# A change to a kernel

A Trainium2 kernel in raw Bass. Each change is traced through the code before it is run; then its result is given, and at the end why.

## The inputs

From the reference program:

~~~python
kernel_name = 'mk_gnn_resnorm_d2_gnn_r32_d7b6f4'
~~~

The reference program's inputs, by name, type and shape:

~~~text
x: float32 [3125, 64]
src: int32 [100000]
dst: int32 [100000]
edge_attr_16: float32 [100000, 16]
L0_gnn_W_att: float32 [64, 16]
L0_gnn_W_i: float32 [64, 64]
L0_gnn_b_i: float32 [64]
L0_gnn_W_j: float32 [64, 64]
L0_gnn_b_j: float32 [64]
L0_gnn_W_v: float32 [64, 64]
L0_gnn_b_v: float32 [64]
L0_gnn_res_dense_W: float32 [3, 64, 64]
L0_gnn_res_dense_b: float32 [3, 64]
L0_gnn_res_res_W: float32 [3, 64, 64]
L0_gnn_res_res_b: float32 [3, 64]
L0_gnn_gate: float32 [64]
L1_gnn_l1_wq: float32 [64, 128]
L1_gnn_l1_bq: float32 [128]
L1_gnn_l1_wk: float32 [64, 128]
L1_gnn_l1_bk: float32 [128]
L1_gnn_l1_wv: float32 [64, 128]
L1_gnn_l1_bv: float32 [128]
L1_gnn_l1_ws: float32 [64, 64]
L1_gnn_l1_bs: float32 [64]
L1_gnn_l2_wq: float32 [64, 128]
L1_gnn_l2_bq: float32 [128]
L1_gnn_l2_wk: float32 [64, 128]
L1_gnn_l2_bk: float32 [128]
L1_gnn_l2_wv: float32 [64, 128]
L1_gnn_l2_bv: float32 [128]
L1_gnn_l2_ws: float32 [64, 64]
L1_gnn_l2_bs: float32 [64]
~~~

## The kernel

This version passes the check below. Parts that the changes do not touch are left out, as marked.

~~~python
from contextlib import ExitStack
import concourse.bass as bass
from concourse import mybir
N = 3125
E = 100000
F = 64
R = 16
P = 125
NT = N // P
EJ = E // P
G = 8
NG = EJ // G
# ... lines 13 to 24 stand in the diff
HEADS = 2
EXP_LN_SET = 6
VW = F + 1
ATT = NC * NT
def build(nc, x, src, dst, edge_attr, W_att, W_i, b_i, W_j, b_j, W_v, b_v, rd_W, rd_b, rr_W, rr_b, gate,
# ... lines 30 to 33 left out
    ALU = mybir.AluOpType
    ACT = mybir.ActivationFunctionType
    AX = mybir.AxisListType.X
    layers = [(wq1, bq1, wk1, bk1, wv1, bv1, ws1, bs1), (wq2, bq2, wk2, bk2, wv2, bv2, ws2, bs2)]
# ... lines 38 to 44 stand in the diff
        def sb(name, cols, dt=f32):
            return ctx.enter_context(nc.sbuf_tensor(name, [128, cols], dt))
        sems = {}
        def sem(name):
# ... lines 49 to 55 stand in the diff
        SKt = sb("skip_nodes", NT * F)
        hTt = sb("h_features", ND)
# ... lines 58 to 64 stand in the diff
        qct = sb("q_chunk", D)
        WL = sb("layer_weights", 2 * (128 + 128 + 192))
        BC = sb("bias_columns", 12)
        ident = sb("identity", 128)
        identh = sb("identity16", 128, f16)
        small = sb("small", 192)
        halfc = sb("half_column", 1)
        kh = sb("keys16", 2 * G, f16)
        PS = ctx.enter_context(nc.psum_tensor("PS", [128, 8, 512], f32))
        def grid(t, a, off=0, b=None, parts=128):
            return t[0:parts, off:off + a * b].rearrange("p (a b) -> p a b", b=b)
        X = Xt[0:P, :].rearrange("p (j h f) -> p j h f", h=2, f=F)
        X1 = grid(X1t, NT, 0, F, P)
        H = grid(Ht, NT, 0, F, P)
        SK = grid(SKt, NT, 0, F, P)
        BD = grid(SKt, 9, 0, 128)
        BDraw = grid(T, 9, 0, 128)
        xT2 = O1t[:, 0:HC]
        M = kTt[:, 0:HC]
        Z = qTt[:, 0:HC]
        LG = Vt[:, 0:HC]
        XA = hTt[:, 0:HC]
# ... lines 87 to 93 stand in the diff
            return at[0] - n
        o = take(EJ)
        src_i = T[0:P, o:o + EJ].bitcast(i32)
        o = take(EJ)
        dst_i = T[0:P, o:o + EJ].bitcast(i32)
        SelS = grid(T, G, take(G * P), P, P)
        SelD = grid(T, G, take(G * P), P, P)
        SelP = grid(T, G, take(G * P), P, P)
        tmpP = grid(T, G, take(G * P), P, P)
        tmpS = grid(T, G, take(G * P), P, P)
        gx = [T[0:P, o:o + G * F] for o in (take(G * F), take(G * F))]
        msg = grid(T, G, take(G * F), F, P)
        cm = [T[0:P, o:o + G * F] for o in (take(G * F), take(G * F))]
        f8 = [T[0:P, o:o + G * R] for o in (take(G * R), take(G * R))]
        o = take(P)
        fT = T[:, o:o + P]
        o = take(G * F)
        Wblk = T[:, o:o + G * F]
        o = take(P)
        low = T[0:P, o:o + P]
        o = take(R)
# ... lines 115 to 125 stand in the diff
        sidx = [col(G).bitcast(i32) for _ in range(2)]
        cidx = [col(G).bitcast(i32) for _ in range(2)]
        cnt = [col(G) for _ in range(2)]
        trash_i = col(2).bitcast(i32)
        trash = col(2)
# ... lines 131 to 147 stand in the diff
        lnsum, lnvar = T[0:P, 9000:9000 + NT], T[0:P, 9100:9100 + NT]
        lnsq = grid(T, NT, 10000, F, P)
        def wq_(l):
            return WL[0:F + 1, l * 448:l * 448 + 128]
        def wk_(l):
            return WL[0:F + 1, l * 448 + 128:l * 448 + 256]
        def wv_(l):
            return WL[0:F + 1, l * 448 + 256:l * 448 + 448]
        pairs = [PS[:, 0:3, 0:500], PS[:, 3:4, 0:P]]
        block_at = [PS[:, j // 4, (j % 4) * P:(j % 4 + 1) * P] for j in range(HALF)]
        node_at = [PS[0:P, j // 4, (j % 4) * 128:(j % 4 + 1) * 128] for j in range(HALF)]
        lin5 = PS[:, 0:5, 0:LC]
        def five(v):
            return v.rearrange("p (a b) -> p a b", a=5)
# ... lines 162 to 168 stand in the diff
            for h in range(2):
                q = slice(64 * h, 64 * h + 64)
                for i, w in enumerate((W_i, W_j, W_v)):
                    sp.dma_start(BDraw[q, i, q], w).then_inc(sem("weights_loaded"), 16)
                for i, w in ((3, rd_W), (6, rr_W)):
                    sp.dma_start(BDraw[q, i:i + 3, q], w.rearrange("k g f -> g k f")).then_inc(sem("weights_loaded"), 16)
                for i, b in enumerate((b_i, b_j, b_v, gate)):
                    sp.dma_start(BC[q, i:i + 1], b.rearrange("(f o) -> f o", o=1)).then_inc(sem("weights_loaded"), 16)
                for i, b in ((4, rd_b), (7, rr_b)):
                    sp.dma_start(BC[q, i:i + 3], b.rearrange("k f -> f k")).then_inc(sem("weights_loaded"), 16)
            sp.dma_start(Watt, W_att).then_inc(sem("watt_loaded"), 16)
            sp.dma_start(src_i, src.rearrange("(p j) -> p j", p=P)).then_inc(sem("edges_loaded"), 16)
            sp.dma_start(dst_i, dst.rearrange("(p j) -> p j", p=P)).then_inc(sem("edges_loaded"), 16)
            for l, (wq, bq, wk, bk, wv, bv, ws, bs) in enumerate(layers):
                for w, b, dest in ((wq, bq, wq_(l)), (wk, bk, wk_(l)), (wv, bv, wv_(l)[:, 0:128]), (ws, bs, wv_(l)[:, 128:192])):
                    sp.dma_start(dest[0:F, :], w).then_inc(sem("layer_weights"), 16)
                    sp.dma_start(dest[F:F + 1, :], b.rearrange("(o f) -> o f", o=1)).then_inc(sem("layer_weights"), 16)
            sp.wait_ge(sem("fills_set"), 2)
            for u in range(ACCS):
                sp.dma_start(acc_dram[u].rearrange("(p t) f -> p (t f)", p=P), zero_tile).then_inc(sem("sums_cleared"), 16)
            for t in range(NT):
# ... lines 190 to 196 stand in the diff
                sp.dma_start(Wblk[R * j:R * j + R, F * j:F * j + F], WattT).then_inc(sem("wblk_ready"), 16)
            fe = edge_attr.rearrange("(p j) r -> p (j r)", p=P)
            def load_f(g, u, first):
                if not first:
                    sp.wait_ge(sem("fT_in_psum"), g - 1)
                sp.dma_start(f8[u], fe[:, bass.ds(g * (G * R), G * R)]).then_inc(sem(f"f_loaded{u}"), 16)
            for u in range(2):
                load_f(u, u, True)
            with sp.Fori(1, NG // 2) as k:
                for u in range(2):
# ... lines 207 to 228 stand in the diff
            nc.gpsimd.memset(BDraw, 0.0).then_inc(sem("bd_zeroed"), 1)
            nc.gpsimd.memset(ident[:, :], 0.0).then_inc(sem("ident_zeroed"), 1)
            pool.wait_ge(sem("ident_zeroed"), 1)
            nc.gpsimd.affine_select(out=ident[:, :], in_=ident[:, :], compare_op=ALU.not_equal, fill=1.0, base=0,
                                    pattern=[[-1, 128]], channel_multiplier=1).then_inc(sem("ident_ready"), 1)
            nc.gpsimd.memset(zero_tile, 0.0).then_inc(sem("fills_set"), 1)
            nc.gpsimd.memset(cfill, -0.5).then_inc(sem("fills_set"), 1)
# ... lines 236 to 240 left out
            nc.gpsimd.iota(trash_i[:, 0:1], pattern=[[0, 1]], base=N, channel_multiplier=1).then_inc(sem("trash_iota"), 1)
            nc.gpsimd.iota(trash_i[:, 1:2], pattern=[[0, 1]], base=N * ND, channel_multiplier=1).then_inc(sem("trash_iota"), 1)
            def settled():
                pool.sem_inc(sem("pool_waited"), 1)
# ... lines 245 to 259 left out
            def group(g, u, gathers, scatters):
# ... lines 261 to 265 left out
                settled()
# ... lines 267 to 271 left out
            pool.wait_ge(sem("xj_stored"), 16)
# ... lines 273 to 278 left out
            with pool.Fori(2, NG // 2) as k:
                for u in range(2):
                    group(2 * k + u, u, True, True)
# ... lines 282 to 296 stand in the diff
            def load_exp_ln():
                act.add_instruction(mybir.InstLoadActFuncSet(name=nc.get_next_instruction_name(), engine=mybir.EngineType.Activation, act_func_set_id=EXP_LN_SET, ins=[], outs=[]))
            load_exp_ln()
            def ssp(z):
# ... lines 301 to 305 left out
                nc.scalar.activation(LG, LG, ACT.Exp, scale=-1.0).then_inc(sem("ssp_exp"), 1)
                act.wait_ge(sem("ssp_exp"), k + 1)
                nc.scalar.activation(LG, LG, ACT.Ln, scale=0.5, bias=halfc[:, :]).then_inc(sem("ssp_ln"), 1)
# ... lines 309 to 315 left out
            nc.scalar.activation(xT2[:, 0:1500].rearrange("p (a b) -> p a b", a=3), pairs[0], ACT.Copy).then_inc(sem("xT_copied"), 1)
            nc.scalar.activation(xT2[:, 1500:HC].rearrange("p (a b) -> p a b", a=1), pairs[1], ACT.Copy).then_inc(sem("xT_copied"), 1)
# ... lines 318 to 321 left out
            nc.scalar.activation(BD[:, 0:8, :].rearrange("p (a b) c -> p a (b c)", a=2), PS[:, 4:6, :], ACT.Copy).then_inc(sem("bd_ready"), 1)
            nc.scalar.activation(BD[:, 8, :], PS[:, 6, 0:128], ACT.Copy).then_inc(sem("bd_ready"), 1)
            act.wait_ge(sem("watt_in_psum"), 1)
            nc.scalar.activation(WattT, PS[0:R, 7, 0:F], ACT.Copy).then_inc(sem("wattT_copied"), 1)
# ... lines 326 to 328 left out
            for h in range(2):
                nc.scalar.activation(XJn[:, HALF * h:HALF * h + 12, :].rearrange("p (a b) f -> p a b f", a=3),
                                     PS[0:P, 0:3, :].rearrange("p a (b h f) -> p a b h f", h=2, f=F)[:, :, :, h, :],
                                     ACT.Copy).then_inc(sem("xj_part"), 1)
                nc.scalar.activation(XJn[:, HALF * h + 12, :], PS[0:P, 3, F * h:F * h + F], ACT.Copy).then_inc(sem("xj_part"), 1)
            act.wait_ge(sem("xj_part"), 4)
            act.sem_inc(sem("xj_nodes"), 1)
            lin_bias(0)
            ssp(Z)
            def edge_group(g, u, first):
                act.wait_ge(sem("fT_in_psum"), g + 1)
                act.wait_ge(sem("g_in_psum"), g)
                nc.scalar.activation(fT, PS[:, 4, 0:P], ACT.Copy).then_inc(sem("fT_copied"), 1)
# ... lines 342 to 345 left out
                nc.scalar.activation(cm[u], PS[0:P, 6, :], ACT.Copy).then_inc(sem("combined"), 1)
# ... lines 347 to 359 left out
            for h in range(2):
                nc.scalar.activation(H[:, HALF * h:HALF * h + 12, :].rearrange("p (a b) f -> p a b f", a=3),
                                     PS[0:P, 0:3, :].rearrange("p a (b h f) -> p a b h f", h=2, f=F)[:, :, :, h, :],
                                     ACT.Copy).then_inc(sem("y_nodes"), 1)
            nc.scalar.activation(H[:, 12, :], PS[0:P, 3, 0:F], ACT.Copy).then_inc(sem("y_nodes"), 1)
            def ln_act(k):
                act.wait_ge(sem("ln_centered"), k + 1)
                nc.scalar.activation(lnsq, H, ACT.Square).then_inc(sem("ln_squared"), 1)
                act.wait_ge(sem("ln_var"), k + 1)
                nc.scalar.activation(lnvar, lnvar, ACT.Sqrt).then_inc(sem("ln_std"), 1)
# ... lines 370 to 430 stand in the diff
            ssp_n, lin_n = [0], [0]
            def ssp(z, dest):
                ssp_n[0] += 1
                dve.wait_ge(sem("ssp_ln"), ssp_n[0])
                nc.vector.scalar_tensor_tensor(dest, z, 0.0, LG, ALU.max, ALU.add).then_inc(sem("ssp_done"), 1)
            chain = [0]
            def link(ins):
                chain[0] += 1
                ins.then_inc(sem("vector_chain"), 1)
# ... lines 440 to 443 left out
            nc.vector.tensor_copy(identh[:, :], ident[:, :]).then_inc(sem("ident16_ready"), 1)
# ... lines 445 to 448 left out
            def stage(g, u):
                sl = bass.ds(g * G, G)
                nc.vector.tensor_copy(srcf, src_i[:, sl]).then_inc(sem("keys_copied"), 1)
                nc.vector.tensor_copy(dstf, dst_i[:, sl]).then_inc(sem("keys_copied"), 1)
                nc.vector.tensor_copy(dcur[u], dst_i[:, sl]).then_inc(sem("keys_copied"), 1)
                nc.vector.tensor_scalar(srch, src_i[:, sl], float(-(N // 2)), None, ALU.add).then_inc(sem("keys_copied"), 1)
                nc.vector.tensor_scalar(dsth, dst_i[:, sl], float(-(N // 2)), None, ALU.add).then_inc(sem("keys_copied"), 1)
                dve.wait_ge(sem("keys_copied"), 5 * g + 5)
                dve.sem_inc(sem("staged"), 1)
            def compute(g, u, k, first, last):
# ... lines 459 to 467 left out
                nc.vector.tensor_tensor(SelP, SelS, SelD, ALU.mult).then_inc(sem("pairs"), 1)
                lowb = low.unsqueeze(1).to_broadcast([P, G, P])
                nc.vector.tensor_tensor(tmpS, SelS, lowb, ALU.mult).then_inc(sem("before_s"), 1)
                dve.wait_ge(sem("pairs"), g + 1)
                nc.vector.tensor_tensor(tmpP, SelP, lowb, ALU.mult).then_inc(sem("before_p"), 1)
# ... lines 473 to 476 left out
                nc.vector.tensor_reduce(cnt[u], SelP, AX, ALU.add).then_inc(sem("counted"), 1)
                dve.wait_ge(sem("before_s"), g + 1)
                nc.vector.tensor_reduce(preS, tmpS, AX, ALU.add).then_inc(sem("earlier"), 1)
                dve.wait_ge(sem("before_p"), g + 1)
                nc.vector.tensor_reduce(preP, tmpP, AX, ALU.add).then_inc(sem("earlier"), 1)
                nc.vector.scalar_tensor_tensor(base, srcf, float(ND), dstf, ALU.mult, ALU.add).then_inc(sem("cells"), 1)
                nc.vector.tensor_scalar(tS, srcf, -1.0, trash[:, 0:1], ALU.mult, ALU.add).then_inc(sem("to_trash"), 1)
                dve.wait_ge(sem("cells"), g + 1)
                nc.vector.tensor_scalar(tC, base, -1.0, trash[:, 1:2], ALU.mult, ALU.add).then_inc(sem("to_trash"), 1)
                dve.wait_ge(sem("to_trash"), 2 * g + 2)
                dve.wait_ge(sem("earlier"), 2 * g + 2)
                nc.vector.scalar_tensor_tensor(tS, preS, 0.0, tS, ALU.is_gt, ALU.mult).then_inc(sem("moved"), 1)
                nc.vector.scalar_tensor_tensor(tC, preP, 0.0, tC, ALU.is_gt, ALU.mult).then_inc(sem("moved"), 1)
# ... lines 490 to 494 left out
                dve.sem_inc(sem("indexed"), 1)
# ... lines 496 to 499 left out
                nc.vector.tensor_tensor(msg.rearrange("p a b -> p (a b)"), gx[u], PS[0:P, 5, :], ALU.mult).then_inc(sem("messages"), 1)
# ... lines 501 to 514 left out
            for u in range(1, ACCS - 1):
                dve.wait_ge(sem(f"sums_loaded{u}"), 16)
                link(nc.vector.tensor_tensor(ACC[0], ACC[0], ACC[u], ALU.add))
            dve.wait_ge(sem(f"sums_loaded{ACCS - 1}"), 16)
            nc.vector.tensor_tensor(AGG[:, :, 0, :], ACC[0][:, 0:HALF, :], ACC[ACCS - 1][:, 0:HALF, :], ALU.add).then_inc(sem("pad_zeroed"), 1)
            nc.vector.tensor_tensor(AGG[:, 0:NT - HALF, 1, :], ACC[0][:, HALF:NT, :], ACC[ACCS - 1][:, HALF:NT, :], ALU.add).then_inc(sem("pad_zeroed"), 1)
            dve.wait_ge(sem("pad_zeroed"), 4)
            dve.sem_inc(sem("sums_ready"), 1)
            dve.wait_ge(sem("sum_blocks"), 1)
            nc.vector.tensor_tensor(M[:, 0:1500].rearrange("p (a b) -> p a b", a=3), M[:, 0:1500].rearrange("p (a b) -> p a b", a=3),
                                    pairs[0], ALU.add).then_inc(sem("m_part"), 1)
            nc.vector.tensor_tensor(M[:, 1500:HC], M[:, 1500:HC], PS[:, 3, 0:P], ALU.add).then_inc(sem("m_part"), 1)
            dve.wait_ge(sem("m_part"), 2)
            dve.sem_inc(sem("m_updated"), 1)
            lin_n[0] = 2
            for k in range(3):
# ... lines 531 to 533 left out
                nc.vector.scalar_tensor_tensor(five(M), lin5, BC[:, 7 + k:8 + k], five(M), ALU.add, ALU.add).then_inc(sem("res_added"), 1)
                dve.wait_ge(sem("res_added"), k + 1)
                dve.sem_inc(sem("lin_used"), 1)
                dve.sem_inc(sem("m_updated"), 1)
            ssp(M, XA)
            dve.wait_ge(sem("lin_used"), 9)
            link(nc.vector.scalar_tensor_tensor(Z, xT2, BC[:, 3:4], Z, ALU.mult, ALU.add))
            nc.vector.tensor_tensor(Z, Z, xT2, ALU.add).then_inc(sem("y_ready"), 1)
            def layernorm(k, dest):
                link(nc.vector.tensor_reduce(lnsum, H, AX, ALU.add))
                link(nc.vector.tensor_scalar(lnsum, lnsum, 1.0 / F, None, ALU.mult))
                nc.vector.tensor_tensor(H, H, lnsum.unsqueeze(2).to_broadcast([P, NT, F]), ALU.subtract).then_inc(sem("ln_centered"), 1)
                dve.wait_ge(sem("ln_squared"), k + 1)
                link(nc.vector.tensor_reduce(lnvar, lnsq, AX, ALU.add))
                nc.vector.tensor_scalar(lnvar, lnvar, 1.0 / F, 1e-5, ALU.mult, ALU.add).then_inc(sem("ln_var"), 1)
                dve.wait_ge(sem("ln_std"), k + 1)
                link(nc.vector.reciprocal(lnvar, lnvar))
                return nc.vector.tensor_tensor(dest, H, lnvar.unsqueeze(2).to_broadcast([P, NT, F]), ALU.mult)
# ... lines 552 to 559 stand in the diff
                    nc.vector.memset(V[:, :, h, F:F + 1], 1.0).then_inc(sem("ones_set"), 1)
                for b in range(13):
                    n = min(2, NT - 2 * b)
                    dve.wait_ge(sem("v_in_psum"), 13 * l + b + 1)
                    pv = PS[0:P, 2 + b % 4, 0:n * 192].rearrange("p (t c) -> p t c", t=n)
# ... lines 565 to 612 stand in the diff
                                             rec.rearrange("p t h -> p (t h)").unsqueeze(2).to_broadcast([P, NT * HEADS, F]), ALU.mult))
                link(nc.vector.tensor_tensor(H, att4[:, :, 0, :], att4[:, :, 1, :], ALU.add))
                ins = nc.vector.scalar_tensor_tensor(H, H, 0.5, SK, ALU.mult, ALU.add)
                if l == 0:
                    link(ins)
                    dve.sem_inc(sem("h_ready"), 1)
                else:
                    link(ins)
            link(nc.vector.tensor_tensor(H, H, X1, ALU.add))
            layernorm(1, H).then_inc(sem("result_ready"), 1)
        @block.tensor
        def _(pe):
            lin_n = [0]
            def lin(w, v):
                pe.wait_ge(sem("lin_used"), lin_n[0])
                lin_n[0] += 1
                for a in range(5):
                    ins = nc.tensor.matmul(PS[:, a, 0:LC], BD[:, w, :], v[:, a * LC:(a + 1) * LC], start=True, stop=True)
                ins.then_inc(sem("lin_done"), 1)
# ... lines 632 to 634 left out
            def to_features(a, name):
                for j in range(HALF):
                    ins = nc.tensor.transpose(block_at[j], a[:, j, :, :].rearrange("p h f -> p (h f)"), ident[0:P, 0:P])
                ins.then_inc(sem(name), 1)
            def to_nodes(a, name):
                for j in range(HALF):
                    ins = nc.tensor.transpose(node_at[j], a[:, j * P:(j + 1) * P], ident[:, :])
                ins.then_inc(sem(name), 1)
            to_features(X, "x_blocks")
            pe.wait_ge(sem("weights_loaded"), 16 * 22)
            for i in range(9):
                ins = nc.tensor.transpose(PS[:, 4 + i // 4, (i % 4) * 128:(i % 4 + 1) * 128], BDraw[:, i, :], ident[:, :])
            ins.then_inc(sem("bd_in_psum"), 1)
            pe.wait_ge(sem("watt_loaded"), 16)
            nc.tensor.transpose(PS[0:R, 7, 0:F], Watt, ident[0:F, 0:F]).then_inc(sem("watt_in_psum"), 1)
# ... lines 650 to 659 left out
            def edge_group(g, u, k):
                pe.wait_ge(sem("staged"), g + 1)
                pe.wait_ge(sem("matched"), 4 * g)
                for key, bank in ((srch, 0), (dsth, 2)):
                    for s in range(G):
                        ins = nc.tensor.matmul(PS[0:P, bank + s // 4, (s % 4) * P:(s % 4 + 1) * P],
                                               key[:, s:s + 1].to_broadcast([P, P]), identh[0:P, 0:P], start=True, stop=True)
                ins.then_inc(sem("keys_in_psum"), 1)
                pe.wait_ge(sem(f"f_loaded{u}"), 16 * (k + 1))
                pe.wait_ge(sem("fT_copied"), g)
                nc.tensor.transpose(PS[:, 4, 0:P], f8[u], ident[0:P, 0:P]).then_inc(sem("fT_in_psum"), 1)
# ... lines 671 to 676 left out
                for s in range(G):
                    ins = nc.tensor.matmul(PS[0:P, 6, s * F:(s + 1) * F], SelS[:, s, :], msg[:, s, :], start=True, stop=True)
                ins.then_inc(sem("comb_in_psum"), 1)
# ... lines 680 to 697 left out
            for l in range(2):
                Hin = X1 if l == 0 else H
                pe.wait_ge(sem("h_ready"), l + 1)
                for b in range(7):
                    n = min(4, NT - 4 * b)
                    for t in range(n):
# ... lines 704 to 783 stand in the diff
    import numpy as _np
    import concourse.bacc as _bacc
    from concourse import mybir as _mybir
# ... lines 787 to 789 left out
    for name in _INS:
        a = _np.ascontiguousarray(inputs[name])
        arrays[f"in_{name}_dram"] = a
        args.append(nc.dram_tensor(f"in_{name}_dram", a.shape, _mybir.dt.from_np(a.dtype), kind="ExternalInput").ap())
    for i, (shape, dtype) in enumerate(_OUTS):
        dt = _mybir.dt.from_np(_np.dtype(dtype))
        args.append(nc.dram_tensor(f"out_{i}_dram", shape, dt, kind="ExternalOutput").ap())
# ... lines 797 to 799 left out
~~~

## The check

Each version is built for the chip and then run in the instruction-level simulator with its race detector on. The run must end, and the outputs must be finite and agree with the reference within bounds. A version can fail by a data race, a semaphore race, a deadlock, NaN or inf, wrong values, a read of memory that it has not written, or a refusal by the build. The simulator fills memory that was never written with NaN and refuses most reads of bytes that still belong to an earlier tile.

## Change 1, to the kernel above

~~~diff
--- before.py
+++ after.py
@@ -13,12 +13,13 @@
 HALF = (NT + 1) // 2
 HC = HALF * P
 LC = HC // 5
-D = 450
-NC = -(-N // D)
+BLK = 2
+D = BLK * P
+NC = -(-NT // BLK)
 ND = NC * D
-DP = D // NT
-DB = D // 5
+QC = ND // 10
 RING = 5
+LAG = 4
 ACCS = G
 BIG = 1e30
 FLOOR = -1e20
@@ -38,7 +39,8 @@
     xj_dram = nc.dram_tensor("xj_rows", [N, F], f32, kind="Internal").ap()
     acc_dram = [nc.dram_tensor(f"message_sums{u}", [N + P, F], f32, kind="Internal").ap() for u in range(ACCS)]
     cnt_dram = nc.dram_tensor("edge_counts", [N * ND + P, 1], f32, kind="Internal").ap()
-    cnt_rows = cnt_dram[0:N * ND, :].rearrange("(p t d) o -> p t (d o)", p=P, t=NT)
+    cnt_rows = cnt_dram[0:N * ND, :].rearrange("(t p d) o -> p t (d o)", p=P, t=NT)
+    log_dram = nc.dram_tensor("log_counts", [NT, P, ND], f32, kind="Internal").ap()
     ctx = ExitStack()
     with ctx:
         ctx.enter_context(nc.allow_non_contiguous_dma(reason="short bias columns"))
@@ -49,7 +51,7 @@
             if name not in sems:
                 sems[name] = ctx.enter_context(nc.semaphore(name))
             return sems[name]
-        T = sb("scores", NT * HEADS * D)
+        T = sb("scores", 2 * NT * HEADS * D)
         Xt = sb("x_nodes", (NT + 1) * F)
         X1t = sb("x1_nodes", NT * F)
         Ht = sb("h_nodes", NT * F)
@@ -58,7 +60,7 @@
         qTt = sb("q_features", ND)
         kTt = sb("k_features", ND)
         Vt = sb("v_nodes", NT * HEADS * VW)
-        O1t = sb("attended1", ND)
+        O1t = sb("attended", NC * BLK * HEADS * VW)
         Rt = sb("running_max", HEADS * D)
         MBt = sb("max_of_targets", HEADS * D)
         CL = sb("counts_and_logs", 2 * RING * D)
@@ -87,7 +89,7 @@
         XJ = T[:, 1200:1200 + HC]
         XJn = grid(T, NT + 1, 3000, F, P)
         zero_tile = T[0:P, 5000:5000 + 26 * F]
-        cfill = CL[0:P, 0:ND]
+        cfill = T[0:P, 21000:21000 + ND]
         at = [7000]
         def take(n):
             at[0] += n
@@ -115,11 +117,11 @@
         Watt = T[0:F, o:o + R]
         o = take(F)
         WattT = T[0:R, o:o + F]
-        assert at[0] <= NT * HEADS * D
+        assert at[0] <= 21000
         sc = [0]
         def col(n, parts=P):
             sc[0] += n
-            assert sc[0] <= 192
+            assert sc[0] <= 160
             return small[0:parts, sc[0] - n:sc[0]]
         srcf, dstf, tS, tC, base, sumC, preS, preP = (col(G) for _ in range(8))
         dcur = [col(G).bitcast(i32) for _ in range(2)]
@@ -131,17 +133,17 @@
         srch, dsth = kh[0:P, 0:G], kh[0:P, G:2 * G]
         ACC = [grid(T, NT, u * NT * F, F, P) for u in range(ACCS)]
         AGG = X
-        Tt = T[0:P, :].rearrange("p (i h d) -> p i h d", i=NT, h=HEADS)
+        Tt = T[0:P, :].rearrange("p (b i h d) -> p b i h d", b=2, i=NT, h=HEADS)
         RM = Rt[0:P, :].rearrange("p (h d) -> p h d", h=HEADS)
         MB = MBt[0:P, :].rearrange("p (h d) -> p h d", h=HEADS)
         Cb = [CL[0:P, r * D:(r + 1) * D] for r in range(RING)]
         Lb = [CL[0:P, (RING + r) * D:(RING + r + 1) * D] for r in range(RING)]
         hT = hTt[0:F + 1, :]
-        qT, kT, qc = qTt[:, :], kTt[:, :].rearrange("c (t p) -> c t p", t=NT), qct[:, :]
+        qT, kT, qc = qTt[:, :], kTt[:, :], qct[:, :]
         V = Vt[0:P, :].rearrange("p (t h c) -> p t h c", t=NT, h=HEADS)
-        OT = [hTt[0:VW, :], O1t[0:VW, :]]
-        mrow = small[0:DB, 160:170]
-        NDn = T[0:P, 0:NT * HEADS * VW].rearrange("p (t h c) -> p t h c", t=NT, h=HEADS)
+        AO = O1t[0:P, :]
+        mrow = small[0:P, 160:160 + BLK * HEADS]
+        NDn = AO[:, 0:NT * HEADS * VW].rearrange("p (t h c) -> p t h c", t=NT, h=HEADS)
         rec = T[0:P, 4000:4000 + NT * HEADS].rearrange("p (t h) -> p t h", t=NT)
         att = grid(T, NT * HEADS, 5000, F, P)
         att4 = T[0:P, 5000:5000 + NT * HEADS * F].rearrange("p (t h c) -> p t h c", t=NT, h=HEADS)
@@ -162,7 +164,7 @@
         block = ctx.enter_context(nc.Block())
         @block.sync
         def _(sp):
-            xv = x.rearrange("(p t) f -> p t f", p=P)
+            xv = x.rearrange("(t p) f -> p t f", p=P)
             sp.dma_start(X[:, :, 0, :], xv[:, 0:HALF, :]).then_inc(sem("x_loaded"), 16)
             sp.dma_start(X[:, 0:NT - HALF, 1, :], xv[:, HALF:NT, :]).then_inc(sem("x_loaded"), 16)
             sp.wait_ge(sem("bd_zeroed"), 1)
@@ -190,7 +192,7 @@
                 sp.dma_start(cnt_rows[:, t, :], cfill).then_inc(sem("counts_cleared"), 16)
             sp.dma_start(cnt_dram[N * ND:N * ND + P, :], cfill[:, 0:1]).then_inc(sem("counts_cleared"), 16)
             sp.wait_ge(sem("xj_nodes"), 1)
-            sp.dma_start(xj_dram.rearrange("(p t) f -> p t f", p=P), XJn[:, 0:NT, :]).then_inc(sem("xj_stored"), 16)
+            sp.dma_start(xj_dram.rearrange("(t p) f -> p t f", p=P), XJn[:, 0:NT, :]).then_inc(sem("xj_stored"), 16)
             sp.wait_ge(sem("wblk_zeroed"), 1)
             sp.wait_ge(sem("wattT_copied"), 1)
             for j in range(G):
@@ -207,22 +209,40 @@
                     load_f(2 * k + u, u, False)
             for u in range(ACCS):
                 sp.wait_ge(sem(f"sum_added{u}"), 16 * NG)
-                sp.dma_start(ACC[u], acc_dram[u][0:N, :].rearrange("(p t) f -> p t f", p=P)).then_inc(sem(f"sums_loaded{u}"), 16)
+                sp.dma_start(ACC[u], acc_dram[u][0:N, :].rearrange("(t p) f -> p t f", p=P)).then_inc(sem(f"sums_loaded{u}"), 16)
             sp.wait_ge(sem("count_added"), 16 * EJ)
             for l in range(2):
-                def load_c(c, i, first):
+                if l:
+                    for r in range(RING):
+                        sp.wait_ge(sem(f"log_stored{r}"), 16 * ATT // RING)
+                def settled():
+                    sp.sem_inc(sem("sync_waited"), 1)
+                def load(c, i):
                     n = l * ATT + c * NT + i
                     r = i % RING
-                    if not first:
-                        sp.wait_ge(sem("log_ready"), n - RING + 1)
-                    sp.dma_start(Cb[r], cnt_rows[:, i, bass.ds(c * D, D)]).then_inc(sem(f"count_loaded{r}"), 16)
-                for i in range(NT):
-                    load_c(0, i, l == 0 and i < RING)
+                    if not (isinstance(n, int) and n < RING):
+                        sp.wait_ge(sem("scored"), n - RING + 1)
+                        if l == 0:
+                            sp.wait_ge(sem(f"log_stored{r}"), 16 * (NT // RING) * c + 16 * (i // RING))
+                        settled()
+                    src_rows = log_dram.rearrange("t p d -> p t d") if l else cnt_rows
+                    sp.dma_start(Cb[r], src_rows[:, i, bass.ds(c * D, D)]).then_inc(sem(f"count_loaded{r}"), 16)
+                def store(c, i):
+                    n = l * ATT + c * NT + i
+                    sp.wait_ge(sem("masked"), n + 1)
+                    settled()
+                    sp.dma_start(log_dram[i, :, bass.ds(c * D, D)], Cb[i % RING]).then_inc(sem(f"log_stored{i % RING}"), 16)
+                def chunk(c):
+                    for i in range(NT + 3):
+                        if i < NT:
+                            load(c, i)
+                        if l == 0 and i >= 3:
+                            store(c, i - 3)
+                chunk(0)
                 with sp.Fori(1, NC) as c:
-                    for i in range(NT):
-                        load_c(c, i, False)
+                    chunk(c)
             sp.wait_ge(sem("result_ready"), 1)
-            sp.dma_start(out.rearrange("(p t) f -> p t f", p=P), H).then_inc(sem("stored"), 16)
+            sp.dma_start(out.rearrange("(t p) f -> p t f", p=P), H).then_inc(sem("stored"), 16)
             sp.wait_ge(sem("stored"), 16)
         @block.gpsimd
         def _(pool):
@@ -282,15 +302,16 @@
             for u in range(2):
                 group(NG + u, u, False, True)
             for l in range(2):
-                def shift(c, i):
+                def shift(c, b, i):
                     if i == 0:
                         pool.wait_ge(sem("max_spread"), l * NC + c + 1)
-                    nc.gpsimd.tensor_tensor(Tt[:, i], Tt[:, i], MB, ALU.subtract).then_inc(sem("shifted"), 1)
-                with pool.Fori(1, NC) as c:
-                    for i in range(NT):
-                        shift(c - 1, i)
+                    nc.gpsimd.tensor_tensor(Tt[:, b, i], Tt[:, b, i], MB, ALU.subtract).then_inc(sem("shifted"), 1)
+                with pool.Fori(0, NC // 2) as k:
+                    for b in range(2):
+                        for i in range(NT):
+                            shift(2 * k + b, b, i)
                 for i in range(NT):
-                    shift(NC - 1, i)
+                    shift(NC - 1, 0, i)
         @block.scalar
         def _(act):
             ssp_n, lin_n = [0], [0]
@@ -370,61 +391,58 @@
             ln_act(0)
             load_exp_ln()
             for l in range(2):
-                hv = hT[0:F, 0:N].rearrange("c (p t) -> c t p", t=NT)
                 act.wait_ge(sem("hT_cleared"), l + 1)
                 for b in range(7):
                     n = min(4, NT - 4 * b)
                     act.wait_ge(sem("h_block"), 7 * l + b + 1)
-                    nc.scalar.activation(hv[:, 4 * b:4 * b + n, :],
-                                         PS[0:F, b, 0:n * P].rearrange("c (t p) -> c t p", t=n), ACT.Copy
+                    nc.scalar.activation(hT[0:F, 4 * b * P:(4 * b + n) * P], PS[0:F, b, 0:n * P], ACT.Copy
                                          ).then_inc(sem("hT_copied"), 1)
-                for c in range(NC):
-                    act.wait_ge(sem("qk_in_psum"), 2 * NC * l + 2 * c + 1)
-                    nc.scalar.activation(qT[:, c * D:(c + 1) * D], PS[:, 0, 0:D], ACT.Copy, scale=0.125).then_inc(sem("qk_copied"), 1)
-                    act.wait_ge(sem("qk_in_psum"), 2 * NC * l + 2 * c + 2)
-                    nc.scalar.activation(kT[:, :, c * DP:(c + 1) * DP], PS[:, 1, 0:D].rearrange("c (p t) -> c t p", t=NT), ACT.Copy
-                                         ).then_inc(sem("qk_copied"), 1)
+                for c in range(10):
+                    act.wait_ge(sem("qk_in_psum"), 20 * l + 2 * c + 1)
+                    nc.scalar.activation(qT[:, c * QC:(c + 1) * QC], PS[:, 0, 0:QC], ACT.Copy, scale=0.125).then_inc(sem("qk_copied"), 1)
+                    act.wait_ge(sem("qk_in_psum"), 20 * l + 2 * c + 2)
+                    nc.scalar.activation(kT[:, c * QC:(c + 1) * QC], PS[:, 1, 0:QC], ACT.Copy).then_inc(sem("qk_copied"), 1)
                 def logs(c, i):
-                    n = l * ATT + c * NT + i
-                    act.wait_ge(sem(f"count_loaded{i % RING}"), 16 * (NT // RING) * c + 16 * (l * ATT // RING + i // RING + 1))
+                    n = c * NT + i
+                    act.wait_ge(sem(f"count_loaded{i % RING}"), 16 * (NT // RING) * c + 16 * (i // RING + 1))
                     if not (isinstance(n, int) and n < RING):
-                        act.wait_ge(sem("log_ready"), n - RING + 1)
+                        act.wait_ge(sem("masked"), n - RING + 1)
                     nc.scalar.activation(Lb[i % RING], Cb[i % RING], ACT.Abs).then_inc(sem("magnitude"), 1)
                     act.wait_ge(sem("magnitude"), n + 1)
                     nc.scalar.activation(Lb[i % RING], Lb[i % RING], ACT.Ln, bias=halfc[0:P, :]).then_inc(sem("logged"), 1)
-                def exps(c, i):
+                def exps(c, b, i):
                     n = l * ATT + c * NT + i
                     act.wait_ge(sem("shifted"), n + 1)
-                    nc.scalar.activation(Tt[:, i], Tt[:, i], ACT.Exp).then_inc(sem("weighed"), 1)
-                def stage(c, first, last):
+                    nc.scalar.activation(Tt[:, b, i], Tt[:, b, i], ACT.Exp).then_inc(sem("weighed"), 1)
+                def stage(c, b, first, last):
                     if not last:
-                        act.wait_ge(sem("scores_in_psum"), l * ATT + c * NT)
+                        if not (isinstance(c, int) and l == 0 and c == 0):
+                            act.wait_ge(sem("scores_in_psum"), l * ATT + c * NT)
                         if isinstance(c, int) and c == 0:
-                            act.wait_ge(sem("qk_copied"), 2 * NC * (l + 1))
+                            act.wait_ge(sem("qk_copied"), 20 * (l + 1))
                         nc.scalar.activation(qc, qT[:, bass.ds(c * D, D)], ACT.Copy).then_inc(sem("qc_ready"), 1)
+                    if not last and l == 0:
+                        for i in range(LAG):
+                            logs(c, i)
+                    if not first:
+                        act.wait_ge(sem("max_in_psum"), l * NC + c)
+                        nc.scalar.activation(MB, PS[0:P, 7, 0:HEADS * D].rearrange("p (h d) -> p h d", h=HEADS), ACT.Copy).then_inc(sem("max_spread"), 1)
                     for i in range(NT):
-                        if not last:
-                            logs(c, i)
                         if not first:
-                            exps(c - 1, i)
-                    if not last:
-                        act.wait_ge(sem("max_in_psum"), l * NC + c + 1)
-                        act.wait_ge(sem("shifted"), l * ATT + c * NT)
-                        nc.scalar.activation(MB, PS[0:P, 6:8, 0:D], ACT.Copy).then_inc(sem("max_spread"), 1)
+                            exps(c - 1, 1 - b, i)
+                        if not last and l == 0 and i + LAG < NT:
+                            logs(c, i + LAG)
                     if not first:
                         act.wait_ge(sem("weighted_sums"), l * ATT + c * NT)
-                        for h in range(HEADS):
-                            nc.scalar.activation(OT[h][:, bass.ds((c - 1) * D, D)], PS[0:VW, 4 + h, 0:D], ACT.Copy
-                                                 ).then_inc(sem("attended"), 1)
-                stage(0, True, False)
-                with act.Fori(1, NC) as c:
-                    stage(c, False, False)
-                stage(NC, False, True)
-                for b in range(9):
-                    n = min(3, NT - 3 * b)
-                    act.wait_ge(sem("att_block"), 9 * l + b + 1)
-                    nc.scalar.activation(NDn[:, 3 * b:3 * b + n].rearrange("p t h c -> p (t h c)"), PS[0:P, b % 8, 0:n * HEADS * VW], ACT.Copy
-                                         ).then_inc(sem("att_copied"), 1)
+                        nc.scalar.activation(AO[:, bass.ds((c - 1) * (BLK * HEADS * VW), BLK * HEADS * VW)],
+                                             PS[0:P, 6 - b, 0:BLK * HEADS * VW], ACT.Copy).then_inc(sem("attended"), 1)
+                if l == 0:
+                    act.sem_inc(sem("attended"), 2)
+                stage(0, 0, True, False)
+                with act.Fori(0, NC // 2) as k:
+                    stage(2 * k + 1, 1, False, False)
+                    stage(2 * k + 2, 0, False, False)
+                stage(NC, 1, False, True)
             ln_act(1)
         @block.vector
         def _(dve):
@@ -552,8 +570,6 @@
             dve.wait_ge(sem("y_nodes"), 3)
             layernorm(0, X1).then_inc(sem("h_ready"), 1)
             for l in range(2):
-                if l:
-                    dve.wait_ge(sem("att_block"), 9 * l)
                 link(nc.vector.memset(hTt[0:F + 1, :], 0.0))
                 nc.vector.memset(hTt[F:F + 1, :], 1.0).then_inc(sem("hT_cleared"), 1)
                 for h in range(HEADS):
@@ -565,48 +581,48 @@
                     for h in range(HEADS):
                         nc.vector.tensor_copy(V[:, 2 * b:2 * b + n, h, 0:F], pv[:, :, F * h:F * h + F]).then_inc(sem("v_copied"), 1)
                     nc.vector.tensor_copy(SK[:, 2 * b:2 * b + n, :], pv[:, :, 128:192]).then_inc(sem("v_copied"), 1)
-                def running(c, i):
+                def log_mask(c, i):
+                    dve.wait_ge(sem("logged"), c * NT + i + 1)
+                    nc.vector.scalar_tensor_tensor(Cb[i % RING], Cb[i % RING], BIG, Lb[i % RING], ALU.mult, ALU.min
+                                                   ).then_inc(sem("masked"), 1)
+                def score(c, b, i):
                     n = l * ATT + c * NT + i
+                    if l == 0:
+                        dve.wait_ge(sem("masked"), n + 1)
+                    else:
+                        dve.wait_ge(sem(f"count_loaded{i % RING}"), 16 * (NT // RING) * c + 16 * (l * ATT // RING + i // RING + 1))
+                    dve.wait_ge(sem("scores_in_psum"), n + 1)
+                    nc.vector.tensor_tensor(Tt[:, b, i], PS[0:P, i % RING, 0:HEADS * D].rearrange("p (h d) -> p h d", h=HEADS),
+                                            Cb[i % RING].unsqueeze(1).to_broadcast([P, HEADS, D]), ALU.add).then_inc(sem("scored"), 1)
+                def running(c, b, i):
+                    n = l * ATT + c * NT + i
+                    dve.wait_ge(sem("scored"), n + 1)
                     if i == 0:
-                        dve.wait_ge(sem("max_moved"), l * NC + c)
-                        nc.vector.tensor_copy(RM, Tt[:, 0]).then_inc(sem("max_run"), 1)
+                        nc.vector.tensor_copy(RM, Tt[:, b, 0]).then_inc(sem("max_run"), 1)
                     else:
                         dve.wait_ge(sem("max_run"), n)
-                        nc.vector.tensor_tensor(RM, RM, Tt[:, i], ALU.max).then_inc(sem("max_run"), 1)
-                def log_mask(c, i):
-                    n = l * ATT + c * NT + i
-                    dve.wait_ge(sem("logged"), n + 1)
-                    nc.vector.scalar_tensor_tensor(Lb[i % RING], Cb[i % RING], BIG, Lb[i % RING], ALU.mult, ALU.min
-                                                   ).then_inc(sem("masked"), 1)
-                def score(c, i):
-                    n = l * ATT + c * NT + i
-                    dve.wait_ge(sem("masked"), n + 1)
-                    dve.wait_ge(sem("scores_in_psum"), n + 1)
-                    if not (isinstance(c, int) and c == 0):
-                        dve.wait_ge(sem("weighted_sums"), n - NT + 1)
-                    s = 2 * (i % 2)
-                    nc.vector.tensor_tensor(Tt[:, i], PS[0:P, s:s + 2, 0:D], Lb[i % RING].unsqueeze(1).to_broadcast([P, HEADS, D]),
-                                            ALU.add).then_inc(sem("scored"), 1)
-                    dve.wait_ge(sem("scored"), n + 1)
-                    dve.sem_inc(sem("log_ready"), 1)
-                def stage_att(c):
+                        nc.vector.tensor_tensor(RM, RM, Tt[:, b, i], ALU.max).then_inc(sem("max_run"), 1)
+                def column_max(c):
+                    dve.wait_ge(sem("max_moved"), l * NC + c + 1)
+                    nc.vector.tensor_reduce(mrow, PS[0:P, 7, 0:HEADS * D].rearrange("p (a b) -> p a b", b=P), AX, ALU.max
+                                            ).then_inc(sem("max_reduced"), 1)
+                    dve.wait_ge(sem("max_reduced"), l * NC + c + 1)
+                    nc.vector.tensor_scalar(mrow, mrow, FLOOR, None, ALU.max).then_inc(sem("max_ready"), 1)
+                def stage_att(c, b, first):
                     for i in range(NT + 2):
-                        if i < NT:
+                        if i < NT and l == 0:
                             log_mask(c, i)
                         if i >= 2:
-                            score(c, i - 2)
-                            running(c, i - 2)
-                    dve.wait_ge(sem("max_moved"), l * NC + c + 1)
-                    for b in range(3):
-                        n = min(4, 10 - 4 * b)
-                        nc.vector.tensor_reduce(mrow[:, 4 * b:4 * b + n], PS[0:DB, b, 0:n * P].rearrange("p (a b) -> p a b", a=n), AX, ALU.max
-                                                ).then_inc(sem("max_reduced"), 1)
-                    dve.wait_ge(sem("max_reduced"), 3 * (l * NC + c) + 3)
-                    nc.vector.tensor_scalar(mrow, mrow, FLOOR, None, ALU.max).then_inc(sem("max_ready"), 1)
-                stage_att(0)
-                with dve.Fori(1, NC) as c:
-                    stage_att(c)
-                dve.wait_ge(sem("att_copied"), 9 * (l + 1))
+                            score(c, b, i - 2)
+                            if i == 2 and not first:
+                                column_max(c - 1)
+                            running(c, b, i - 2)
+                stage_att(0, 0, True)
+                with dve.Fori(0, NC // 2) as k:
+                    stage_att(2 * k + 1, 1, False)
+                    stage_att(2 * k + 2, 0, False)
+                column_max(NC - 1)
+                dve.wait_ge(sem("attended"), 2 + NC * (l + 1))
                 link(nc.vector.tensor_scalar(rec, NDn[:, :, :, F], 1e-16, None, ALU.add))
                 link(nc.vector.reciprocal(rec, rec))
                 link(nc.vector.tensor_tensor(att, NDn.rearrange("p t h c -> p (t h) c")[:, :, 0:F],
@@ -704,80 +720,75 @@
                         ins = nc.tensor.transpose(PS[0:F, b, t * P:(t + 1) * P], Hin[:, 4 * b + t, :], ident[0:P, 0:P])
                     ins.then_inc(sem("h_block"), 1)
                 pe.wait_ge(sem("hT_copied"), 7 * (l + 1))
-                hv = hT[:, 0:N].rearrange("c (p t) -> c t p", t=NT)
                 def qk(c, w, bank, n):
                     pe.wait_ge(sem("qk_copied"), max(n - 1, 0))
-                    nc.tensor.matmul(PS[:, bank, 0:D], w, hT[:, c * D:(c + 1) * D], start=True, stop=True).then_inc(sem("qk_in_psum"), 1)
+                    nc.tensor.matmul(PS[:, bank, 0:QC], w, hT[:, c * QC:(c + 1) * QC], start=True, stop=True).then_inc(sem("qk_in_psum"), 1)
                 def values(b):
                     n = min(2, NT - 2 * b)
                     v = 13 * l + b
                     pe.wait_ge(sem("v_copied"), 3 * max(v - 3, 0))
                     for t in range(n):
-                        ins = nc.tensor.matmul(PS[0:P, 2 + b % 4, t * 192:(t + 1) * 192], hv[:, 2 * b + t, :], wv_(l), start=True, stop=True)
+                        ins = nc.tensor.matmul(PS[0:P, 2 + b % 4, t * 192:(t + 1) * 192], hT[:, (2 * b + t) * P:(2 * b + t + 1) * P], wv_(l), start=True, stop=True)
                     ins.then_inc(sem("v_in_psum"), 1)
-                for c in range(NC):
-                    qk(c, wq_(l), 0, 2 * NC * l + 2 * c)
-                    qk(c, wk_(l), 1, 2 * NC * l + 2 * c + 1)
+                for c in range(10):
+                    qk(c, wq_(l), 0, 20 * l + 2 * c)
+                    qk(c, wk_(l), 1, 20 * l + 2 * c + 1)
                     values(c)
-                for b in range(NC, 13):
+                for b in range(10, 13):
                     values(b)
-                pe.wait_ge(sem("qk_copied"), 2 * NC * (l + 1))
+                pe.wait_ge(sem("qk_copied"), 20 * (l + 1))
                 pe.wait_ge(sem("v_copied"), 39 * (l + 1))
                 pe.wait_ge(sem("ones_set"), 2 * (l + 1))
                 def scores(c, i):
                     n = l * ATT + c * NT + i
-                    pe.wait_ge(sem("scored"), n if i == 0 else n - 1)
+                    if not (isinstance(n, int) and n < RING):
+                        pe.wait_ge(sem("scored"), n - RING + 1)
                     for h in range(HEADS):
-                        ins = nc.tensor.matmul(PS[0:P, 2 * (i % 2) + h, 0:D], kT[64 * h:64 * h + 64, i, 0:P], qc[64 * h:64 * h + 64, :],
-                                               start=True, stop=True)
+                        ins = nc.tensor.matmul(PS[0:P, i % RING, h * D:(h + 1) * D], kT[64 * h:64 * h + 64, i * P:(i + 1) * P],
+                                               qc[64 * h:64 * h + 64, :], start=True, stop=True)
                     ins.then_inc(sem("scores_in_psum"), 1)
-                def weighted(c, i):
+                def weighted(c, b, i):
                     n = l * ATT + c * NT + i
                     pe.wait_ge(sem("weighed"), n + 1)
                     if i == 0:
-                        pe.wait_ge(sem("attended"), 2 * (l * NC + c))
-                    for h in range(HEADS):
-                        ins = nc.tensor.matmul(PS[0:VW, 4 + h, 0:D], V[:, i, h, :], Tt[:, i, h, :], start=i == 0, stop=i == NT - 1)
+                        pe.wait_ge(sem("attended"), l * NC + c + 1)
+                    for a in range(BLK):
+                        for h in range(HEADS):
+                            o = (HEADS * a + h) * VW
+                            ins = nc.tensor.matmul(PS[0:P, 5 + b, o:o + VW], Tt[:, b, i, h, a * P:(a + 1) * P], V[:, i, h, :],
+                                                   start=i == 0 and a == 0 and h == 0, stop=i == NT - 1, skip_group_check=True)
                     ins.then_inc(sem("weighted_sums"), 1)
-                def stage_att(c, first, last):
+                def move_max(c):
+                    pe.wait_ge(sem("max_run"), l * ATT + (c + 1) * NT)
+                    for q in range(BLK * HEADS):
+                        ins = nc.tensor.transpose(PS[0:P, 7, q * P:(q + 1) * P], Rt[0:P, q * P:(q + 1) * P], ident[0:P, 0:P])
+                    ins.then_inc(sem("max_moved"), 1)
+                def spread_max(c):
+                    pe.wait_ge(sem("max_ready"), l * NC + c + 1)
+                    for q in range(BLK * HEADS):
+                        ins = nc.tensor.matmul(PS[0:P, 7, q * P:(q + 1) * P], mrow[:, q:q + 1].to_broadcast([P, P]),
+                                               ident[0:P, 0:P], start=True, stop=True)
+                    ins.then_inc(sem("max_in_psum"), 1)
+                def stage_att(c, b, first, last):
                     if not last:
                         pe.wait_ge(sem("qc_ready"), l * NC + c + 1)
-                        if not (isinstance(c, int) and l == 0 and c == 0):
-                            pe.wait_ge(sem("max_reduced"), 3 * (l * NC + c))
-                    for i in range(NT + 1):
-                        if i >= 1 and not first:
-                            weighted(c - 1, i - 1)
-                        if i < NT and not last:
+                    for i in range(LAG):
+                        if not last:
                             scores(c, i)
-                    if last:
-                        return
-                    pe.wait_ge(sem("scored"), l * ATT + (c + 1) * NT)
-                    pe.wait_ge(sem("max_run"), l * ATT + (c + 1) * NT)
-                    for b in range(10):
-                        ins = nc.tensor.transpose(PS[0:DB, b // 4, (b % 4) * P:(b % 4 + 1) * P],
-                                                  RM[:, b // 5, (b % 5) * DB:(b % 5 + 1) * DB], ident[0:P, 0:P])
-                    ins.then_inc(sem("max_moved"), 1)
-                    pe.wait_ge(sem("max_ready"), l * NC + c + 1)
-                    pe.wait_ge(sem("max_spread"), l * NC + c)
-                    for b in range(10):
-                        ins = nc.tensor.matmul(PS[0:P, 6 + b // 5, (b % 5) * DB:(b % 5 + 1) * DB], mrow[:, b:b + 1].to_broadcast([DB, P]),
-                                               ident[0:DB, 0:DB], start=True, stop=True)
-                    ins.then_inc(sem("max_in_psum"), 1)
-                stage_att(0, True, False)
-                with pe.Fori(1, NC) as c:
-                    stage_att(c, False, False)
-                stage_att(NC, False, True)
-                pe.wait_ge(sem("attended"), 2 * NC * (l + 1))
-                ov = [OT[h][:, 0:N].rearrange("c (p t) -> c t p", t=NT) for h in range(HEADS)]
-                for b in range(9):
-                    n = min(3, NT - 3 * b)
-                    if b == 8:
-                        pe.wait_ge(sem("att_copied"), 9 * l + 1)
-                    for t in range(n):
-                        for h in range(HEADS):
-                            ins = nc.tensor.transpose(PS[0:P, b % 8, (2 * t + h) * VW:(2 * t + h + 1) * VW], ov[h][:, 3 * b + t, :],
-                                                      ident[0:VW, 0:VW])
-                    ins.then_inc(sem("att_block"), 1)
+                        if not first and i == 0:
+                            move_max(c - 1)
+                        if not first and i == LAG - 1:
+                            spread_max(c - 1)
+                    for i in range(NT):
+                        if not last and i + LAG < NT:
+                            scores(c, i + LAG)
+                        if not first:
+                            weighted(c - 1, 1 - b, i)
+                stage_att(0, 0, True, False)
+                with pe.Fori(0, NC // 2) as k:
+                    stage_att(2 * k + 1, 1, False, False)
+                    stage_att(2 * k + 2, 0, False, False)
+                stage_att(NC, 1, False, True)
 _INS = ['x', 'src', 'dst', 'edge_attr_16', 'L0_gnn_W_att', 'L0_gnn_W_i', 'L0_gnn_b_i', 'L0_gnn_W_j', 'L0_gnn_b_j', 'L0_gnn_W_v', 'L0_gnn_b_v', 'L0_gnn_res_dense_W', 'L0_gnn_res_dense_b', 'L0_gnn_res_res_W', 'L0_gnn_res_res_b', 'L0_gnn_gate', 'L1_gnn_l1_wq', 'L1_gnn_l1_bq', 'L1_gnn_l1_wk', 'L1_gnn_l1_bk', 'L1_gnn_l1_wv', 'L1_gnn_l1_bv', 'L1_gnn_l1_ws', 'L1_gnn_l1_bs', 'L1_gnn_l2_wq', 'L1_gnn_l2_bq', 'L1_gnn_l2_wk', 'L1_gnn_l2_bk', 'L1_gnn_l2_wv', 'L1_gnn_l2_bv', 'L1_gnn_l2_ws', 'L1_gnn_l2_bs']
 _OUTS = [((3125, 64), 'float32')]
 def kernel(**inputs):
~~~

### Trace

1. Hunks, in order.
- Constants: D=250, NC=13, ND=3250, QC=325, LAG=4, ATT=325. DP and DB go.
- DRAM: `cnt_rows`, x, xj, sums and out become "(t p)"; `log_dram` [25,125,3250] is new.
- SBUF: T doubles per chunk; O1t becomes 3380 columns; `cfill` moves to T[21000:24250]; mrow is small[160:164]; NDn moves into O1t.
- SP: loads and log stores, `log_stored{r}`, `sync_waited`.
- Pool: shift by parity b.
- ACT: q/k copies in 10 pieces, logs only in layer 0, MB from bank 7, AO from bank 6-b, `attended` preset by 2.
- DVE: masks in place in Cb, `column_max` one chunk late.
- PE: scores in banks 0-4, sums in 5-6, max in 7; final transposes removed.

2. Does SBUF fit? Floats: T 25000, Xt 1664, X1/H/SK 4800, hT/q/k 9750, V 3250, O1t 3380, R and MB 1000, CL 2500, qc 250, WL 896, BC 12, ident 128, identh 64, small 192, half 1, kh 8. The sum is 52895, or 211580 bytes. Rounding each tensor up to 32 bytes adds 228, giving 211808. The Trainium skill's SBUF page gives about 208 KiB usable, 212992. The old total was 211460. It fits.

3. Do carve-outs in T collide? `take` runs 7000 + 1600 + 4000 + 1024 + 512 + 1024 + 256 + 125 + 512 + 125 + 16 + 64 = 16258, below 21000. `cfill` ends at 24250 of 25000. `col` uses 64+64+4=132, below 160. T[21000:] is next written by scores in half b=1, long after the clears, because SP waits `count_added` before loading counts and scores need masks made from them.

4. Is node numbering consistent? A cell is src*3250+dst. `cnt_rows` puts src=t*125+p on partition p, block t. kT block i is columns i*125.., so score partition p is the same src. The largest cell is about 3125*3250 = 10156250 plus 124, below 2^24, exact in fp32. x, xj, sums and out all use t*P+p. hT block t is written at t*P and values read there. Consistent.

5. q/k pieces: 10*325=3250, and 325 fits a bank. `qk` at n waits n-1 copies, which covers the prior user n-2 of the same bank. `values` for b=0..12 wait 3*(v-3), covering v-4. The final waits 20(l+1) and 39(l+1) clear banks 0-5 before scores.

6. Count ring, layer 0. Load i=0..4 of chunk 0 are free. Load 5 waits scored>=1 and log_stored0>=16; store(0) was issued at iteration 3, so no self-wait. Chunk 1, i=0: scored>=21 and log_stored0>=80, the five ring-0 stores of chunk 0, issued by iteration 23. Last load: n=324, scored>=320, log_stored4>=16*(60+4)=1024, correct. Abs reads Cb before `logged`, the mask before `masked`, the score before `scored`; each reader is covered. Stores of one ring slot cannot both be in flight, since the next needs a load that waited for the first.

7. Layer 1: SP waits 16*325//5=1040 on every log_stored, so log_dram is complete, all 3250 columns. DVE waits 80c+16*(65+i//5+1), matching 65 earlier loads per slot. Cb in layer 1 already holds the min, and scoring adds it directly. Lb reuse waits `masked` n-4.

8. Is T half b overwritten while PE still reads it? The old `weighted_sums` wait is gone. Score(c,i) waits scores_in_psum n+1. On PE, scores(c,i) follows weighted(c-2,*), issued in stage c-1. The skill's tensor page says matmuls complete in program order, so that semaphore covers those reads. ACT exps and pool shifts of c-2 precede weighted(c-2).

9. Scores banks: scores n writes bank i%5 after scored>=n-4, whose last increment is the read of n-5. Since 25 divides by 5, chunk borders keep the period. Two heads with start=True share a bank at disjoint columns and do not accumulate, so clearing bits loses nothing. Width is 500.

10. Weighted sums: weighted(c) uses bank 5+c%2; ACT in stage c+1 reads 6-b, the same bank. For c=2, PE waits attended>=3 = 2 preset + copy of chunk 0. Layer 1, c=0 waits only 14 while chunk 12's copy makes 15, on the same bank 5. Does that race? DVE waits attended>=2+13 before h_ready, which PE needs first. Ordered. Only the first matmul of the four groups has start; all write the same 125 partitions, so clear bits make the rest overwrite, as the PSUM page describes. Output columns (2a+h)*65 give AO block 2c+a, matching NDn.

11. Bank 7. move_max(c-1) writes it with no wait for the MB copy of c-2. Could ACT still be reading? PE has passed weighted(c-2,0), which waited on `weighed`, whose Exp follows the pool shift, which follows max_spread for c-2. Covered. spread_max waits max_ready, after DVE's reduce. MB rewrite follows exps(c-2,24), hence all shifts. RM is overwritten in running(c,0) only after column_max(c-1) waited max_moved. mrow is rewritten after max_moved, behind the previous spread on PE. q=2h+a orders RM, mrow and MB alike.

12. Can stages deadlock? Stage 1: ACT waits scores_in_psum>=25, copies qc, does logs 0..3, then waits max_in_psum. PE issues scores(1,0), move_max(0) (max_run 25), scores 1..3, spread_max. DVE needs masks 0..2 and score(1,0), then column_max(0). All are available. Afterwards scores(1,5) needs scored 26, already done; scores(1,6) needs score(1,1), hence mask(1,3), from logs 3. Exps need only pool shifts. Middle chunks repeat this. Stage 13 has move and spread without scores, and DVE's trailing column_max(12) serves it. Parity: k=0..5 gives c=1..12, and chunk 12 has b=0 in pool, ACT and PE.

13. Removed waits: att_block before memset of hTt protected OT[0], now unused; layer-0 PE readers finished before attended 15. AO over xT2 comes after y_nodes. rec and att in T are written after all weighted reads.

14. Values: empty columns give -5e29 against floor -1e20, exp 0, and 1e-16 is added before the reciprocal. Padded targets 3125..3249 lie in block 25, outside NDn. No NaN source appears.

15. No fault was found. The riskiest access is the score write into Tt[:, b, i] without the old wait, closed by `dve.wait_ge(sem("scores_in_psum"), n + 1)` with PE order. Remaining doubt lies in the tight SBUF total and in left-out lines. The forecast is a pass.

Verdict before the run: it passes the check (chance of passing: 84 in 100).

### Result

The version failed with a data race.

~~~text
PsumBankConflict: PSUM bank conflict (core 0): PE WRITE(PS) and the earlier PE WRITE(PS) both use PSUM bank 0, partitions 0-31, and nothing orders them: the earlier instruction is PE instruction #2778 and engine PE is only synchronized with PE instructions through #2777. PSUM collision: two Tensor Engine matmuls from different row tiles (stationary operands at SBUF partitions 0 and 64, tiling mode 64x128) write the same PSUM bank quadrant (partitions 0-124 and 0-124) without ordering. The PE array runs different row tiles of one tiling mode concurrently; on trn2 this is NRT error 1004 (PSUM_COLLISION) at 4 or more fp32 columns per matmul and silently wrong sums at 1-2 columns.
Prior Instruction I-5617 :  PE Matmult wait:S[qc_ready]>=1 out=[dt.float32@PS_set:[[4096, 125], [1, 250]]] in=[dt.float32@q_chunk_set:[[250, 64], [1, 250]], dt.float32@k_features_set:[[3250, 64], [1, 125]]] start_tensor_calc=True stop_tensor_calc=True tile_size=(64, 128) tile_position=(0, 0) 
Current Instruction I-5618 :  PE Matmult out=[dt.float32@PS_set+250:[[4096, 125], [1, 250]]] in=[dt.float32@q_chunk_set+16000:[[250, 64], [1, 250]], dt.float32@k_features_set+208000:[[3250, 64], [1, 125]]] start_tensor_calc=True stop_tensor_calc=True tile_size=(64, 128) tile_position=(64, 0)  update:S[scores_in_psum]++1
~~~

## Trying a fix

The message names two PE matmuls, I-5617 and I-5618, with stationary operands at SBUF partitions 0 and 64 and tile_position (0, 0) and (64, 0). Both write PSUM bank 0, at columns 0 and 250. They are heads 0 and 1 of `scores` at n=0, with no wait between them. The change replaced bank `2 * (i % 2) + h` by `i % RING` for both heads. Step 9 weighed only columns and cleared bits; queue order does not separate row tiles. A repair can let head 0 complete before head 1 starts, or give each head its own bank. One bank per head would need ten banks for five slots, and eight exist, so a semaphore wait keeps the ring. Across slots, `scored` already orders reuse of a bank. The other new attention matmuls contract over 125 or 65 rows from partition 0.

~~~diff
--- before.py
+++ after.py
@@ -747,4 +747,7 @@
                         ins = nc.tensor.matmul(PS[0:P, i % RING, h * D:(h + 1) * D], kT[64 * h:64 * h + 64, i * P:(i + 1) * P],
                                                qc[64 * h:64 * h + 64, :], start=True, stop=True)
+                        if h == 0:
+                            ins.then_inc(sem("head_scored"), 1)
+                            pe.wait_ge(sem("head_scored"), n + 1)
                     ins.then_inc(sem("scores_in_psum"), 1)
                 def weighted(c, b, i):
~~~

Head 0 of score n raises `head_scored` to n + 1 on completion, and PE waits for that count before head 1 writes the same bank. The count rises once per `scores` call, 325 per layer, and each later increment follows the wait, so no deadlock or semaphore race arises from it. SBUF does not grow; one semaphore is added, whose total rests on left-out lines. A fault in the long attention loops, hidden until now, is the larger risk. Chance of passing: 80 in 100.

The patched version passed the check.

The pass confirms that the wait on `head_scored` orders the two heads of each slot, and the outputs agree; the patched version was not run on a chip. The patch cures the fault, since head 1 now starts only after head 0 has completed. It keeps the five-slot ring and gives up the overlap of the two row tiles within a slot. The wait was not the only possible repair: a separate bank for each head, with fewer slots, would also keep the two row tiles apart, as `2 * (i % 2) + h` did. No printed line shows another pair to mend.

## Why change 1 failed

The deciding rule is in the message and in the Trainium skill's PSUM page: matmuls from different row tiles must not write one bank and quadrant at once, and software has to order them. Before the change, the bank index `2 * (i % 2) + h` gave each head its own bank, so the pair could run concurrently without harm. A chip would be harmed: the page measured error 1004 at four or more fp32 columns, and here there are 250. This kernel was not run on a chip.

The trace in hindsight. Step 9 went wrong. It says "Two heads with start=True share a bank at disjoint columns and do not accumulate, so clearing bits loses nothing." That is true of the bits, but the step takes it as enough to let the two heads share a bank, and step 15's "No fault was found" rests on that. The slice `64 * h:64 * h + 64` on both operands shows K=64 at start partitions 0 and 64, and the diff removes `2 * (i % 2) + h` in favour of one bank. Those lines, with the PSUM page's sentence on different row tiles, gave the answer before the run.

Step 8 relies on matmuls completing in program order, which the tensor page does state. That fact lets the semaphore on the last matmul cover the earlier ones; it does not keep two row tiles off one bank, and step 9 never drew the distinction. The sum of step 2 and the counts of steps 6, 7 and 10 hold on recount.

Step 3 has a slip: the code takes five grids of `G * P` = 1000 columns (`SelS`, `SelD`, `SelP`, `tmpP`, `tmpS`), so the term 4000 should be 5000 and the total 17258, not 16258. That is still below 21000, so its conclusion stands. Step 15's riskiest access, the overwrite of `Tt`, was not the one reported, and the patched version passed with that access unchanged.

To carry over. When a change moves matmuls whose stationary operands start at different partitions, such as heads at 0 and 64, into one PSUM bank, check the row tiles: disjoint columns and program order do not make writes from different row tiles of one tiling mode to the same bank and quadrant safe. A semaphore wait between them, or a separate bank for each row tile, does.
